# A change to a kernel

A Trainium2 kernel in raw Bass. Each change is traced through the code before it is run; then its result is given, and at the end why.

## The kernel

This version passes the check below. Parts that the changes do not touch are left out, as marked.

~~~python
from contextlib import ExitStack
import numpy as np
import concourse.bass as bass
from concourse import mybir
F32 = mybir.dt.float32
I32 = mybir.dt.int32
BF16 = mybir.dt.bfloat16
ALU = mybir.AluOpType
ACT = mybir.ActivationFunctionType
AX = mybir.AxisListType
P = 128
G = 4
UNROLL = 8
# ... lines 14 to 20 left out
def build(nc, x, src, dst, attr, weight, node_vec, time_w, time_b, Wq, bq, Wk, bk, Wv, bv, We, Wskip, bskip, W1, b1, out):
    N, C = x.shape
    E, MSG = attr.shape
    TD = time_w.shape[0]
    HEADS, CH = 2, C // 2
    KV = 2 * C + 1
    NB = -(-N // P)
    NPAD = NB * P
    TAIL = N - (NB - 1) * P
    TILES = E // P
    ST = -(-TILES // G)
# ... lines 32 to 43 stand in the diff
            return ctx.enter_context(nc.sbuf_tensor(name, shape, dt))
        def sem(name):
            return ctx.enter_context(nc.semaphore(name))
        def sems(name, n):
            return [sem(f"{name}{i}") for i in range(n)]
# ... lines 49 to 55 stand in the diff
        irow = sb("irow", [P, P])
        icol = sb("icol", [P, 1])
        ident = sb("ident", [P, P])
        ones = sb("ones", [P, P])
        zero = sb("zero", [P, 1])
# ... lines 61 to 67 left out
        earlier = sb("earlier", [P, P])
        spare = sb("spare", [P, 1])
        zrow = sb("zrow", [P, C])
        tables = sb("tables", [P, 3, COLS])
        src_t, dst_t, wt_t = (tables[:, a, :] for a in range(3))
        base_of = sb("base_of", [P, STEPS])
        fresh = sb("fresh", [P, STEPS])
        walk_i = sb("walk_i", [65, STEPS], I32)
        col_i, row_i, blk_i = (walk_i[p:p + 1, :] for p in (0, 32, 64))
# ... lines 77 to 89 stand in the diff
        feat_flat = feat[:, :, :, :].rearrange("p s g c -> p (s g c)")
        qb = sb("qb", [P, QS, C])
# ... lines 92 to 98 stand in the diff
        prod = sb("prod", [P, G * C], BF16)
        wv = sb("wv", [P, 2, G, HEADS, HB])
        alpha = sb("alpha", [P, QS, G, HEADS])
        shifted = sb("shifted", [P, 2, G, HEADS])
        junk = sb("junk", [P, 2, G * P], BF16)
        m_tile = sb("m_tile", [P, 2, HEADS])
        m_new = sb("m_new", [P, QS, HEADS])
# ... lines 106 to 119 stand in the diff
            return oh_flat[:, opening[0] - n:opening[0]]
        istep_i = view(STEPS).bitcast(I32)
        istep = view(STEPS)
        W1n = view(C)
        last_upd = view(P)
        lu_t = view(NB)
        xT = view(2 * P).rearrange("p (k n) -> p k n", k=2)
        stage = view(6 * P).rearrange("p (k a e) -> p k a e", k=2, a=3)
        RAW = (NT + 1) * P
        raw = acc[:, 0:3 * RAW].rearrange("p (a c) -> p a c", a=3)
        raw_i = acc[:, 0:3 * RAW].bitcast(I32).rearrange("p (a c) -> p a c", a=3)
        W, bias = kv_flat[:, 0:4 * C], kv_flat[:, 4 * C:8 * C]
# ... lines 132 to 137 stand in the diff
        stats = sb("stats", [P, 2, FB, 6])
        mv = sb("mv", [P, 2, FB, 2])
        std = sb("std", [P, 2, FB])
        rstd = sb("rstd", [P, 2, FB])
        banks = [ctx.enter_context(nc.psum_tensor(f"bank{i}", [P, 512], F32)) for i in range(8)]
# ... lines 143 to 147 left out
        s_iota, s_const, s_load, s_ident = sem("s_iota"), sem("s_const"), sem("s_load"), sem("s_ident")
        s_const2 = sem("s_const2")
        s_w1t, s_w1c = sem("s_w1t"), sem("s_w1c")
        s_tl = sem("s_tl")
        s_tc, s_tp, s_tw = sem("s_tc"), sem("s_tp"), sem("s_tw")
        s_last, s_cmp, s_walk, s_blk, s_tab = sem("s_last"), sem("s_cmp"), sem("s_walk"), sem("s_blk"), sem("s_tab")
        s_lu, s_lut, s_luc = sem("s_lu"), sem("s_lut"), sem("s_luc")
        s_xin, s_xlast = sems("s_xin", 2), sem("s_xlast")
        s_xt, s_xtc, s_proj, s_node, s_xsk = sem("s_xt"), sem("s_xtc"), sem("s_proj"), sem("s_node"), sem("s_xsk")
        s_nout = sems("s_nout", 2)
        s_idx, s_gather = sem("s_idx"), sems("s_gather", KS)
        s_msg, s_q = sems("s_msg", KS), sems("s_q", QS)
        s_oh, s_oht, s_ohtc, s_pen = sem("s_oh"), sem("s_oht"), sem("s_ohtc"), sem("s_pen")
        s_arg, s_ang, s_enc, s_feat, s_featc = sem("s_arg"), sem("s_ang"), sem("s_enc"), sem("s_feat"), sem("s_featc")
        s_e, s_qg, s_alpha, s_kve = sem("s_e"), sem("s_qg"), sem("s_alpha"), sem("s_kve")
        s_row, s_mx, s_mnew, s_drop = sem("s_row"), sem("s_mx"), sem("s_mnew"), sem("s_drop")
# ... lines 164 to 180 stand in the diff
        F_PARTS = 7
        HALF = (range(0, 4), range(4, FB))
        PIECE = 8
        ANG = 5
        FG = NB // FB
        def wait(eng, s, value):
            if not isinstance(value, int) or value > 0:
                eng.wait_ge(s, value)
        class Step:
            def __init__(self, i, k):
                self.i, self.k = i + k // UNROLL, k % UNROLL
                self.s = UNROLL * self.i + self.k
            def before(self, n):
                return self.s - n + 1
            def batch(self):
# ... lines 196 to 209 stand in the diff
            body(0)
            with eng.Fori(1, LOOPS - 2) as i:
# ... lines 212 to 222 stand in the diff
            if NT // 2 > 1:
                with eng.Fori(1, NT // 2) as i:
                    for k in range(2):
                        one(2 * i + k, k, P)
# ... lines 227 to 252 stand in the diff
        def _(sp):
            for a, v in enumerate((src, dst, weight)):
                to = (raw if a == 2 else raw_i)[:, a, :].rearrange("p (j e) -> p j e", e=P)
                for lo in range(0, NT, PIECE):
                    hi = min(lo + PIECE, NT)
                    sp.dma_start(to[:, lo:hi, :], v[lo * P * P:hi * P * P].rearrange("(j t e) -> t j e", t=P, e=P)).then_inc(s_tl, 16)
                sp.dma_start(to[0:TREST, NT, :], v[NT * P * P:E].rearrange("(t e) -> t e", e=P)).then_inc(s_tl, 16)
            sp.wait_ge(s_const, 1)
            sp.dma_start(last_upd[0:NB - 1, :], node_vec[0:N - TAIL].rearrange("(b n) -> b n", n=P)).then_inc(s_lu, 16)
            sp.dma_start(last_upd[NB - 1:NB, 0:TAIL], node_vec[N - TAIL:N].rearrange("(a n) -> a n", a=1)).then_inc(s_lu, 16)
            for j, (w, b) in enumerate(((Wq, bq), (Wskip, bskip), (Wk, bk), (Wv, bv))):
                sp.dma_start(W[:, j * C:(j + 1) * C], w).then_inc(s_load, 16)
                sp.dma_start(bias[:, j * C:(j + 1) * C], b.rearrange("(a c) -> a c", a=1).to_broadcast([P, C])).then_inc(s_load, 16)
# ... lines 266 to 295 left out
            sp.wait_ge(s_proj, NB)
            def step_loads(i):
                for part in part_d:
                    sp.dma_start(part[bass.ds(i * (CLEAR * P), CLEAR * P), :].rearrange("(j p) c -> p j c", p=P),
                                 zrow[:, :].unsqueeze(1).to_broadcast([P, CLEAR, C])).then_inc(s_zero, 16)
                for k in range(UNROLL):
                    st = Step(i, k)
                    row = sp.value_load(row_i[0:1, bass.ds(st.s, 1)], min_val=0, max_val=LASTBASE)
                    blk = sp.value_load(blk_i[0:1, bass.ds(st.s, 1)], min_val=0, max_val=NB - 1)
                    wait(sp, s_feat, st.before(KS))
                    sp.dma_start(feat[:, k, :, TD:TD + MSG], attr[bass.ds(row, G * P), :].rearrange("(g p) c -> p g c", p=P)).then_inc(s_msg[k], 16)
                    wait(sp, s_qg, st.before(QS))
                    sp.dma_start(qb[:, k % QS, :], q_d[bass.ds(blk * P, P), :]).then_inc(s_q[k % QS], 16)
            rounds(sp, step_loads)
# ... lines 310 to 347 stand in the diff
            sp.dma_start(out[full:full + (FB - 1) * P, :].rearrange("(j p) c -> p j c", p=P),
                         as_blocks(f_out[1])[:, 0:FB - 1, :]).then_inc(s_gout[1], 16)
            sp.dma_start(out[N - TAIL:N, :], as_blocks(f_out[1])[0:TAIL, FB - 1, :]).then_inc(s_gout[1], 16)
            sp.wait_ge(s_gout[0], 16 * (FG // 2))
            sp.wait_ge(s_gout[1], 16 * (FG // 2) + 16)
        @block.gpsimd
        def _(pool):
            pool.iota(icol_i[:, :], pattern=[[0, 1]], base=0, channel_multiplier=1).then_inc(s_iota, 1)
            pool.iota(istep_i[:, :], pattern=[[1, STEPS]], base=0, channel_multiplier=0).then_inc(s_iota, 1)
            for k in range(2):
                pool.wait_ge(s_nout[k], 48 * (FG // 2))
            pool.wait_ge(s_tab, 1)
            def take_stage(st):
                k = st.k
                col = pool.value_load(col_i[0:1, bass.ds(st.s, 1)], min_val=0, max_val=COLS - G)
# ... lines 363 to 376 left out
            def arg_stage(st):
                a, done = encodings(st), 3 * st.batch()
                pool.wait_ge(s_idx, st.s + BATCH)
                for j in range(BATCH):
                    pool.wait_ge(s_gather[st.k + j], 16 * G * st.use(KS))
                pool.tensor_tensor(rel[:, :], kv[:, st.k:st.k + BATCH, :, 2 * C].rearrange("p s g -> p (s g)"),
                                   wt[:, st.k:st.k + BATCH, :].rearrange("p s g -> p (s g)"), ALU.subtract).then_inc(s_arg, 1)
                pool.wait_ge(s_arg, done + 1)
                if not isinstance(st.s, int) or st.s >= KS:
                    pool.wait_ge(s_feat, st.s + BATCH - KS + 1)
                pool.tensor_tensor(a, rel[:, :].unsqueeze(2).to_broadcast([P, BATCH * G, TD]),
                                   wrow[:, :].unsqueeze(1).to_broadcast([P, BATCH * G, TD]), ALU.mult).then_inc(s_arg, 1)
                pool.wait_ge(s_arg, done + 2)
                pool.tensor_tensor(a, a, brow[:, :].unsqueeze(1).to_broadcast([P, BATCH * G, TD]), ALU.add).then_inc(s_arg, 1)
            def gathers(i):
                for k in range(UNROLL):
                    at(i, k, (take_stage, 1), (gather_stage, 0))
                    if k % BATCH == 0:
                        at(i, k, (arg_stage, -BATCH))
# ... lines 396 to 401 stand in the diff
                    st = Step(i, k)
                    pool.wait_ge(s_rows, st.s + 1)
                    pool.wait_ge(s_idx1, st.s + 1)
                    for g in range(G):
                        wait(pool, s_scat[g], 16 * st.s)
# ... lines 407 to 413 stand in the diff
            def table_round(j, k, n):
                pe.wait_ge(s_tc, j + 1)
                wait(pe, s_tw, j - 1)
                for a in range(3):
                    op = pe.transpose(banks[k][:, a * P:a * P + n], stage[0:n, k, a, :], ident[0:n, 0:n])
                op.then_inc(s_tp, 1)
# ... lines 420 to 430 stand in the diff
                pe.matmul(banks[3 + j][:, 0:w], ones[0:NB - 1, :], late_row[0:NB - 1, j * w:(j + 1) * w], start=True, stop=True).then_inc(s_blk, 1)
            pe.wait_ge(s_load, 16 * N_LOADS)
            pe.transpose(banks[5][:, 0:C], W1n[:, :], ident[:, :]).then_inc(s_w1t, 1)
            pe.wait_ge(s_const2, 1)
            def turned(i, n):
# ... lines 436 to 442 left out
                pe.transpose(banks[n % 2][:, 0:P], node_x[:, k, n % FB, :], ident[:, :]).then_inc(s_xt, 1)
# ... lines 444 to 491 left out
            def row_stage(st):
                r = st.k % QS
                pe.wait_ge(s_alpha, st.s + 1)
                for h in range(HEADS):
                    wait(pe, s_mx, HEADS * (st.s - 1) + h + 1)
# ... lines 497 to 499 left out
            def oht_stage(st):
                pe.wait_ge(s_oh, st.s + 1)
                wait(pe, s_ohtc, st.s)
                for g in range(G):
                    op = pe.transpose(ohT_ps[:, g * P:(g + 1) * P], oh[:, st.k, g, :], ident[:, :])
                op.then_inc(s_oht, 1)
            def body(i):
# ... lines 507 to 517 stand in the diff
                pe.wait_ge(s_woh, st.s + 1)
                pe.wait_ge(s_same, st.s + 1)
                wait(pe, s_mixc, st.s)
                for g in range(G):
                    op = pe.matmul(banks[1][:, g * P:(g + 1) * P], oh[:, r, g, :], same[:, r, g, :], start=True, stop=True)
# ... lines 523 to 545 stand in the diff
                    pe.wait_ge(s_pin[k], 16 * G * (i + 1))
                wait(pe, s_atc, u - 1)
                for b, j in enumerate(HALF[n % 2]):
                    for g in range(G):
                        op = pe.matmul(banks[2 + n % 2][:, b * P:(b + 1) * P], f_part[k][g][:, j * C:(j + 1) * C], ident[:, :],
# ... lines 551 to 567 left out
        def _(act):
# ... lines 569 to 597 left out
            def weigh_stage(st):
                act.wait_ge(s_ex, st.s + 1)
                act.wait_ge(s_kve, st.s + 1)
                for g in range(G):
                    for h in range(HEADS):
                        op = act.activation(wv[:, st.k % 2, g, h, 0:CH], kve[:, st.k % QS, g, C + h * CH:C + (h + 1) * CH], ACT.Copy,
                                            scale=wv[:, st.k % 2, g, h, CH:HB])
# ... lines 605 to 613 left out
            def ohtc_stage(st):
                r = st.k % QS
                act.wait_ge(s_oht, st.s + 1)
                wait(act, s_me, st.before(QS))
                act.activation(ohT[:, r, :], ohT_ps[:, :], ACT.Copy).then_inc(s_ohtc, 1)
            def pen_stage(st):
                act.wait_ge(s_ohtc, st.s + 1)
                wait(act, s_mx, HEADS * st.before(2))
                act.activation(penT[:, st.k % 2, :], ohT[:, st.k % QS, :], ACT.Identity, scale=BIG, bias=minus_big[:, :]).then_inc(s_pen, 1)
            def body(i):
                for k in range(UNROLL):
                    sines = [(sine_stage, 6)] if k % BATCH == 2 else []
                    at(i, k, (featc_stage, 5), (weigh_stage, 1), (keep_stage, 2), *sines, (exp_stage, 2), (ohtc_stage, 6), (pen_stage, 4))
            act.wait_ge(s_const2, 1)
            act.wait_ge(s_load, 16 * N_LOADS)
            pipeline(act, body)
# ... lines 630 to 638 stand in the diff
                wait(act, s_sum, st.before(QS))
                act.activation(mix[:, r, :], banks[1][:, :], ACT.Copy).then_inc(s_mixc, 1)
            def rows_out(st):
                act.wait_ge(s_sum, st.s + 1)
                for g in range(G):
                    wait(act, s_scat[g], 16 * st.before(KS))
# ... lines 645 to 653 stand in the diff
            def root1(g, k):
                act.wait_ge(s_gv, g + 1)
                act.activation(std[:, k, :], mv[:, k, :, 1], ACT.Sqrt, bias=eps[:, :]).then_inc(s_gsq, 1)
            def close1(i):
                for k in range(2):
                    g = 2 * i + k
                    for h in range(2):
                        u, n = 2 * g + h, len(HALF[h]) * P
                        act.wait_ge(s_at, u + 1)
                        wait(act, s_lin, u - 1)
                        act.activation(aggT[:, h, 0:n], banks[2 + h][:, 0:n], ACT.Copy).then_inc(s_atc, 1)
                    if not isinstance(i, int) or i < FG // 2 - 1:
                        load_parts(g + 2, k)
# ... lines 667 to 673 stand in the diff
            root1(FG - 1, 1)
        @block.vector
        def _(dve):
            dve.memset(zrow[:, :], 0.0)
# ... lines 678 to 685 left out
            dve.memset(dst_t[:, (ST - 1) * G:COLS], float(4 * NPAD)).then_inc(s_clear, 1)
# ... lines 687 to 693 left out
            dve.tensor_scalar(ident[:, :], irow[:, :], icol[:, 0:1], None, ALU.is_equal).then_inc(s_ident, 1)
            def table_round(j, k, n):
                wait(dve, s_tp, j - 1)
                dve.nop(nofuse=True)
                dve.tensor_copy(stage[0:n, k, 0:2, :], raw_i[0:n, 0:2, bass.ds(j * P, P)])
                dve.tensor_copy(stage[0:n, k, 2, :], raw[0:n, 2, bass.ds(j * P, P)]).then_inc(s_tc, 1)
            dve.wait_ge(s_tl, 16 * 3 * (-(-NT // PIECE) + 1))
            table_rounds(dve, table_round)
# ... lines 702 to 713 stand in the diff
            dve.tensor_scalar(late_row[:, 0:STEPS], istep[:, :], at_step[:, 0:1], None, ALU.is_gt).then_inc(s_walk, 1)
            dve.wait_ge(s_blk, 2)
            w = STEPS // 2
            for j in range(2):
                op = dve.tensor_copy(base_of[:, j * w:(j + 1) * w], banks[3 + j][:, 0:w])
            op.then_inc(s_cmp, 1)
            dve.wait_ge(s_cmp, 5)
            dve.tensor_copy(blk_i, base_of[64:65, :])
            dve.tensor_tensor(istep[:, :], istep[:, :], base_of[:, :], ALU.subtract).then_inc(s_cmp, 1)
            dve.wait_ge(s_cmp, 6)
# ... lines 724 to 726 left out
            dve.tensor_tensor(fresh[:, 1:STEPS], base_of[:, 1:STEPS], base_of[:, 0:STEPS - 1], ALU.subtract).then_inc(s_cmp, 1)
            dve.wait_ge(s_cmp, 7)
# ... lines 729 to 734 left out
            dve.tensor_scalar(brow[:, :], brow[:, :], PI / 2, None, ALU.add).then_inc(s_const2, 1)
            dve.wait_ge(s_const2, 1)
            dve.wait_ge(s_luc, 1)
            def nodes(i):
                for k in range(2):
# ... lines 740 to 743 left out
                    dve.tensor_copy(node_row[:, k, :, 4 * C], lu_t[:, bass.ds(g * FB, FB)])
                    for j in range(FB):
                        dve.wait_ge(s_proj, g * FB + j + 1)
                        dve.tensor_tensor(node_row[:, k, j, 0:4 * C], banks[6 + (k * FB + j) % 2][:, :], bias, ALU.add).then_inc(s_node, 1)
                    dve.wait_ge(s_node, (g + 1) * FB)
# ... lines 749 to 754 stand in the diff
                wait(dve, s_agg, st.before(KS))
                dve.tensor_tensor(oh[:, st.k, :, :], irow[:, :].unsqueeze(1).to_broadcast([P, G, P]),
                                  rel_dst[:, st.k, :].unsqueeze(2).to_broadcast([P, G, P]), ALU.is_equal).then_inc(s_oh, 1)
            def angle(n):
# ... lines 759 to 823 left out
            def sum_stage(st):
                k = st.k
                blk = blocks[k]
                dve.wait_ge(s_agg, st.s + 1)
                dve.wait_ge(s_keep, st.s + 1)
                wait(dve, s_acc, st.s)
# ... lines 830 to 833 left out
                op.then_inc(s_acc, 1)
# ... lines 835 to 837 left out
            def body(i):
                for k in range(UNROLL):
                    begin = [(angle(0), 7)] if k % BATCH == 1 else []
                    part = [[(angle(n), 6)] if k % BATCH == 2 else [] for n in range(ANG)]
                    at(i, k, (kve_stage, 4), *part[1], (block_stage, 0), (onehot_stage, 7), *part[2], (alpha_stage, 4), *part[3],
# ... lines 843 to 849 stand in the diff
                    dve.wait_ge(s_f[k], F_PARTS * i + 1)
                    dve.reciprocal(rden[:, k, :], den[:, k, :]).then_inc(s_f[k], 1)
                for k in range(2):
                    dve.wait_ge(s_f[k], F_PARTS * i + 2)
                    dve.tensor_tensor(f_y[k].rearrange("p (j c) -> p j c", c=CH), sums_of(2 * i + k)[:, :, 0:CH],
                                      rden[:, k, :].unsqueeze(2).to_broadcast([P, FB * HEADS, CH]), ALU.mult).then_inc(s_f[k], 1)
                for k in range(2):
                    dve.wait_ge(s_f[k], F_PARTS * i + 3)
                    dve.wait_ge(s_fin[k], 16 * i + 16)
                    dve.tensor_tensor(f_y[k], f_y[k], f_in[k], ALU.add).then_inc(s_f[k], 1)
                for k in range(2):
                    dve.wait_ge(s_f[k], F_PARTS * i + 4)
                    for j in range(FB):
                        op = dve.bn_stats(stats[:, k, j, :], as_blocks(f_y[k])[:, j, :])
                    op.then_inc(s_f[k], 1)
                for k in range(2):
                    dve.wait_ge(s_f[k], F_PARTS * i + 5)
                    dve.nop(nofuse=True)
                    for j in range(FB):
                        op = dve.bn_aggr(mv[:, k, j, :], stats[:, k, j, :])
                    op.then_inc(s_f[k], 1)
                for k in range(2):
                    dve.wait_ge(s_fsq, 2 * i + k + 1)
# ... lines 873 to 907 stand in the diff
                wait(dve, s_idx1, st.before(2))
                dve.nop(nofuse=True)
                for g in range(G):
                    op = dve.tensor_tensor_reduce(junk[:, j, g * P:(g + 1) * P], same[:, r, g, :], earlier[:, :], 1.0, 0.0, ALU.mult, ALU.add,
                                                  twins[:, j, g:g + 1])
                op.then_inc(s_twin, 1)
            def spare_stage(st):
                j = st.k % 2
                dve.wait_ge(s_twin, st.s + 1)
                dve.tensor_scalar(twins[:, j, :], twins[:, j, :], 0.0, spare[:, 0:1], ALU.is_gt, ALU.mult).then_inc(s_spare, 1)
            def place_stage(st):
                k = st.k
# ... lines 920 to 947 stand in the diff
                    j, n = HALF[h][0], len(HALF[h])
                    dve.wait_ge(s_lin, 2 * g + h + 1)
                    dve.tensor_tensor(yb[:, j:j + n, :], xin[:, j:j + n, :], as_blocks(banks[4 + h][:, 0:n * C]), ALU.add).then_inc(s_lind, 1)
                dve.wait_ge(s_lind, 2 * g + 2)
# ... lines 952 to 959 left out
            def normalize(g, i, k):
                dve.wait_ge(s_gsq, g + 1)
                dve.reciprocal(rstd[:, k, :], std[:, k, :]).then_inc(s_gr, 1)
# ... lines 963 to 997 left out
~~~

## The check

Each version is built for the chip and then run in the instruction-level simulator with its race detector on. The run must end, and the outputs must be finite and agree with the reference within bounds. A version can fail by a data race, a semaphore race, a deadlock, NaN or inf, wrong values, a read of memory that it has not written, or a refusal by the build. The simulator fills memory that was never written with NaN and refuses most reads of bytes that still belong to an earlier tile.

## Change 1, to the kernel above

~~~diff
--- before.py
+++ after.py
@@ -32,12 +32,16 @@
     LASTBASE = E - G * P
     PADT = ST * G - TILES
     STEPS = -(-(ST + NB - 1) // UNROLL) * UNROLL
-    COLS = (STEPS - NB + 1) * G
+    STEPS1 = -(-(TILES + NB - 1) // (G * UNROLL)) * UNROLL
+    PAIRS = STEPS1 * G
+    COLS = max((STEPS - NB + 1) * G, PAIRS - NB + 1)
     NT = TILES // P
     TREST = TILES - NT * P
     HB = CH + 1
     FB = 7
     assert G == 4 and C == P and NB % FB == 0 and E % P == 0 and STEPS % UNROLL == 0 and (NB // FB) % 2 == 0
+    LAST = (ST - 1) * G
+    assert LAST == TILES - 1
     ctx = ExitStack()
     with ctx:
         def sb(name, shape, dt=F32):
@@ -49,7 +53,6 @@
         q_d = nc.dram_tensor("q_scratch", (NPAD, C), F32).ap()
         kv_d = nc.dram_tensor("kv_scratch", (NPAD, KV), F32).ap()
         xs_d = nc.dram_tensor("xskip_scratch", (NPAD, C), F32).ap()
-        h_d = nc.dram_tensor("h_scratch", (NPAD, C), F32).ap()
         CLEAR = -(-(NB + 1) // (STEPS // UNROLL))
         part_d = [nc.dram_tensor(f"part_scratch{g}", (CLEAR * (STEPS // UNROLL) * P, C), F32).ap() for g in range(G)]
         icol_i = sb("icol_i", [P, 1], I32)
@@ -77,13 +80,14 @@
         thr = sb("thr", [P, 1])
         before = sb("before", [P, 1])
         at_step = sb("at_step", [P, 1])
+        before1 = sb("before1", [P, 1])
+        at_pair = sb("at_pair", [P, 1])
         acc = sb("acc", [P, NB * HEADS * HB])
         KS, QS = 8, 4
         kv = sb("kv", [P, KS, G, KV])
         kv_flat = kv[:, :, :, :].rearrange("p s g c -> p (s g c)")
         idx = sb("idx", [P, KS, G], I32)
         rel_dst = sb("rel_dst", [P, KS, G])
-        src_f = sb("src_f", [P, KS, G])
         twins = sb("twins", [P, 2, G])
         wt = sb("wt", [P, KS, G])
         feat = sb("feat", [P, KS, G, TD + MSG])
@@ -92,7 +96,8 @@
         oh = sb("oh", [P, KS, G, P])
         ohT = sb("ohT", [P, QS, G * P])
         penT = sb("penT", [P, 2, G * P])
-        featT = sb("featT", [TD + MSG, 2, G * P])
+        featT_all = sb("featT", [P, 2, G * P])
+        featT = featT_all[0:TD + MSG, :, :]
         rel = sb("rel", [P, BATCH * G])
         turns = sb("turns", [P, BATCH * G, TD])
         kve = sb("kve", [P, QS, G, 2 * C])
@@ -106,14 +111,21 @@
         m_drop = sb("m_drop", [P, QS, HEADS])
         keep = sb("keep", [P, QS, HEADS])
         same = ohT[:, :, :].rearrange("p s (g e) -> p s g e", e=P)
-        mix = kve[:, :, :, :].rearrange("p s g c -> p (s g c)")[:, 0:QS * G * P].rearrange("p (s c) -> p s c", s=QS)
-        sum_ring = kv_flat[:, 0:KS * G * C].rearrange("p (s g c) -> p s g c", s=KS, g=G)
+        kve_flat = kve[:, :, :, :].rearrange("p s g c -> p (s g c)")
+        sum_ring = kve_flat[:, 0:KS * G * C].rearrange("p (s g c) -> p s g c", s=KS, g=G)
+        col1_i, place1_i = (kv_flat[p:p + 1, 0:PAIRS].bitcast(I32) for p in (0, 64))
+        base1 = kv_flat[:, PAIRS:2 * PAIRS]
+        taken = kv_flat[:, 2 * PAIRS:2 * PAIRS + KS * 3 * G].rearrange("p (s a g) -> p s a g", s=KS, a=3)
+        ipair_i = kv_flat[:, 0:PAIRS].bitcast(I32)
+        ipair = kve_flat[:, 0:PAIRS]
         W7 = FB * C
         f_in = [feat_flat[:, j * W7:(j + 1) * W7] for j in range(2)]
-        f_y, f_out = ([kv_flat[:, KS * G * C + (2 * a + j) * W7:KS * G * C + (2 * a + j + 1) * W7] for j in range(2)] for a in range(2))
-        f_part = [[acc[:, (G * j + g) * W7:(G * j + g + 1) * W7] for g in range(G)] for j in range(2)]
+        f_y = [v[:, :, :].rearrange("p s e -> p (s e)")[:, 0:W7] for v in (penT, featT_all)]
+        f_out = [kve_flat[:, j * W7:(j + 1) * W7] for j in range(2)]
+        f_part = [[kv_flat[:, (G * j + g) * W7:(G * j + g + 1) * W7] for g in range(G)] for j in range(2)]
+        oh_flat = oh[:, :, :, :].rearrange("p s g n -> p (s g n)")
+        mix = oh_flat[:, QS * G * P:2 * QS * G * P].rearrange("p (s c) -> p s c", s=QS)
         aggT = mix[:, 0:2, :]
-        oh_flat = oh[:, :, :, :].rearrange("p s g n -> p (s g n)")
         opening = [0]
         def view(n):
             opening[0] += n
@@ -132,6 +144,7 @@
         NODE = 4 * C + 1
         node_row = kv_flat[:, 8 * C:8 * C + 2 * FB * NODE].rearrange("p (k j c) -> p k j c", k=2, j=FB)
         node_x = feat_flat[:, 0:2 * FB * C].rearrange("p (k j c) -> p k j c", k=2, j=FB)
+        late_tiles = acc[:, 3 * RAW:3 * RAW + TILES - 1]
         late_row = ohT[:, :, :].rearrange("p s e -> p (s e)")
         den = sb("den", [P, 2, FB * HEADS])
         rden = sb("rden", [P, 2, FB * HEADS])
@@ -164,17 +177,18 @@
         s_me, s_shift, s_keep, s_ex, s_wv, s_agg, s_acc = (sem("s_me"), sem("s_shift"), sem("s_keep"), sem("s_ex"),
                                                             sem("s_wv"), sem("s_agg"), sem("s_acc"))
         s_clear = sem("s_clear")
-        s_fin, s_fout = sems("s_fin", 2), sems("s_fout", 2)
+        s_fin = sems("s_fin", 2)
         s_f = sems("s_f", 2)
         s_fsq = sem("s_fsq")
         s_fdone = sem("s_fdone")
         s_zero = sem("s_zero")
         s_take1, s_woh, s_srow, s_same, s_twin, s_idx1 = (sem("s_take1"), sem("s_woh"), sem("s_srow"), sem("s_same"),
                                                           sem("s_twin"), sem("s_idx1"))
-        s_h, s_mix, s_mixc, s_sum, s_rows, s_scat = (sems("s_h", QS), sem("s_mix"), sem("s_mixc"), sem("s_sum"),
+        s_mix, s_mixc, s_sum, s_rows, s_scat = (sem("s_mix"), sem("s_mixc"), sem("s_sum"),
                                                      sem("s_rows"), sems("s_scat", G))
-        s_spare = sem("s_spare")
-        s_gin, s_pin, s_gout = sems("s_gin", 2), sems("s_pin", 2), sems("s_gout", 2)
+        s_spare, s_rel1 = sem("s_spare"), sem("s_rel1")
+        s_pair, s_left, s_pblk, s_base1, s_tab1 = sem("s_pair"), sem("s_left"), sem("s_pblk"), sem("s_base1"), sem("s_tab1")
+        s_pin, s_gout = sems("s_pin", 2), sems("s_gout", 2)
         s_at, s_atc, s_lin, s_lind = sem("s_at"), sem("s_atc"), sem("s_lin"), sem("s_lind")
         s_gb, s_gst, s_gv, s_gsq, s_gr, s_gdone = (sem("s_gb"), sem("s_gst"), sem("s_gv"), sem("s_gsq"), sem("s_gr"), sem("s_gdone"))
         N_LOADS = 13
@@ -196,14 +210,14 @@
                 return UNROLL // BATCH * self.i + self.k // BATCH
             def use(self, slots):
                 return UNROLL // slots * self.i + self.k // slots + 1
-        LOOPS = STEPS // UNROLL
-        def exists(st):
-            return not isinstance(st.s, int) or 0 <= st.s < STEPS
+        LOOPS, LOOPS1 = STEPS // UNROLL, STEPS1 // UNROLL
+        def exists(st, steps):
+            return not isinstance(st.s, int) or 0 <= st.s < steps
         def encodings(st):
             return feat[:, st.k:st.k + BATCH, :, 0:TD].rearrange("p s g c -> p (s g) c")
-        def at(i, k, *stages):
+        def at(i, k, *stages, steps=STEPS):
             for stage_of, ahead in stages:
-                if exists(Step(i, k + ahead)):
+                if exists(Step(i, k + ahead), steps):
                     stage_of(Step(i, k + ahead))
         def pipeline(eng, body):
             body(-1)
@@ -212,11 +226,11 @@
                 body(i)
             body(LOOPS - 2)
             body(LOOPS - 1)
-        def rounds(eng, body):
+        def rounds(eng, body, loops=LOOPS):
             body(0)
-            with eng.Fori(1, LOOPS - 1) as i:
+            with eng.Fori(1, loops - 1) as i:
                 body(i)
-            body(LOOPS - 1)
+            body(loops - 1)
         def table_rounds(eng, one):
             for j in range(2):
                 one(j, j, P)
@@ -227,26 +241,24 @@
             if NT % 2:
                 one(NT - 1, 0, P)
             one(NT, NT % 2, TREST)
-        assert all(min(UNROLL * r + UNROLL - 1, NB - 1) // FB <= 2 * r + 1 for r in range(FG // 2)) and FG // 2 < LOOPS - 1
-        def second_layer(eng, close, body):
-            close(0, True)
-            body(0)
-            with eng.Fori(1, FG // 2 - 1) as i:
-                close(i, True)
-                body(i)
-            close(FG // 2 - 1, False)
-            body(FG // 2 - 1)
-            with eng.Fori(FG // 2, LOOPS - 1) as i:
-                body(i)
-            body(LOOPS - 1)
+        assert LOOPS1 > 2
+        def chunks(n):
+            return [(lo, min(lo + 512, n)) for lo in range(0, n, 512)]
+        WALK_BANKS = [banks[b] for b in (0, 1, 3, 4, 5, 6, 7)]
+        assert len(chunks(TILES - 1)) <= len(WALK_BANKS) and len(chunks(PAIRS)) <= len(WALK_BANKS)
         def node_rounds(eng, body):
             body(0)
             with eng.Fori(1, FG // 2 - 1) as i:
                 body(i)
             body(FG // 2 - 1)
+        def values(engine, row, st, most):
+            _, found = nc.values_load_multi_w_load_instructions(row[0:1, bass.ds(G * st.s, G)], engines=(engine,), min_val=0, max_val=most)
+            return list(found)
         block = ctx.enter_context(nc.Block())
         def rows_of(d, g):
             return d[bass.ds(g * (FB * P), FB * P), :].rearrange("(j p) c -> p j c", p=P)
+        def h_of(g):
+            return acc[:, bass.ds(g * (FB * HEADS * HB), FB * HEADS * HB)].rearrange("p (j c) -> p j c", c=HEADS * HB)[:, :, 0:C]
         def as_blocks(v):
             return v.rearrange("p (j c) -> p j c", c=C)
         @block.sync
@@ -310,38 +322,17 @@
             sp.wait_ge(s_acc, STEPS)
             def close0_load(g, k):
                 sp.dma_start(as_blocks(f_in[k]), rows_of(xs_d, g)).then_inc(s_fin[k], 16)
-            def close0_store(g, k):
-                sp.wait_ge(s_fdone, g + 1)
-                sp.dma_start(rows_of(h_d, g), as_blocks(f_out[k])).then_inc(s_fout[k], 16)
             close0_load(0, 0)
             close0_load(1, 1)
-            def close0(i, more):
-                for k in range(2):
-                    close0_store(2 * i + k, k)
-                    if more:
-                        close0_load(2 * i + k + 2, k)
-                for k in range(2):
-                    sp.wait_ge(s_fout[k], 16 * (i + 1))
-            def block_loads(i):
-                for k in range(UNROLL):
-                    st = Step(i, k)
-                    blk = sp.value_load(blk_i[0:1, bass.ds(st.s, 1)], min_val=0, max_val=NB - 1)
-                    wait(sp, s_sum, st.before(QS))
-                    sp.dma_start(qb[:, k % QS, :], h_d[bass.ds(blk * P, P), :]).then_inc(s_h[k % QS], 16)
-            second_layer(sp, close0, block_loads)
-            for g in range(G):
-                sp.wait_ge(s_scat[g], 16 * STEPS)
-            def close1_load(g, k):
-                sp.dma_start(as_blocks(f_in[k]), rows_of(h_d, g)).then_inc(s_gin[k], 16)
+            with sp.Fori(0, FG // 2 - 1) as i:
+                for k in range(2):
+                    sp.wait_ge(s_f[k], F_PARTS * i + 4)
+                    close0_load(2 * i + k + 2, k)
             def close1_store(g, k):
                 sp.wait_ge(s_gdone, g + 1)
                 sp.dma_start(rows_of(out, g), as_blocks(f_out[k])).then_inc(s_gout[k], 16)
-            close1_load(0, 0)
-            close1_load(1, 1)
             with sp.Fori(0, FG // 2 - 1) as i:
                 for k in range(2):
-                    sp.wait_ge(s_lind, 2 * (2 * i + k + 1))
-                    close1_load(2 * i + k + 2, k)
                     close1_store(2 * i + k, k)
             close1_store(FG - 2, 0)
             sp.wait_ge(s_gdone, FG)
@@ -396,6 +387,20 @@
             take_stage(Step(0, 0))
             rounds(pool, gathers)
             arg_stage(Step(LOOPS - 1, UNROLL - BATCH))
+            pool.wait_ge(s_acc, STEPS)
+            pool.iota(ipair_i, pattern=[[P, PAIRS]], base=0, channel_multiplier=0).then_inc(s_pair, 1)
+            pool.tensor_copy(tables[:, :, LAST:LAST + 1], tables[:, :, LAST + PADT:LAST + PADT + 1]).then_inc(s_pair, 1)
+            pool.wait_ge(s_pair, 2)
+            pool.tensor_copy(ipair, ipair_i).then_inc(s_pair, 1)
+            for table, masked in ((src_t, 0.0), (dst_t, float(4 * NPAD)), (wt_t, 0.0)):
+                op = pool.memset(table[:, LAST + PADT:LAST + PADT + 1], masked)
+            op.then_inc(s_pair, 1)
+            pool.wait_ge(s_pair, 4)
+            pool.wait_ge(s_base1, 1)
+            pool.tensor_scalar(place1_i, base1[64:65, :], HEADS * HB / P, None, ALU.mult)
+            pool.tensor_tensor(ipair[0:1, :], ipair[0:1, :], base1[0:1, :], ALU.subtract).then_inc(s_pair, 1)
+            pool.wait_ge(s_pair, 5)
+            pool.tensor_scalar(col1_i, ipair[0:1, :], 1.0 / P, None, ALU.mult).then_inc(s_tab1, 1)
             pool.wait_ge(s_zero, 16 * G * LOOPS)
             def scatters(i):
                 for k in range(UNROLL):
@@ -407,7 +412,7 @@
                         pool.nop(nofuse=True)
                         pool.indirect_dma_start(part_d[g], bass.IndirectOffsetOnAxis(ap=idx[:, k, g:g + 1], axis=0),
                                                 sum_ring[:, k, g, :], None, compute_op=ALU.add).then_inc(s_scat[g], 16)
-            rounds(pool, scatters)
+            rounds(pool, scatters, LOOPS1)
         @block.tensor
         def _(pe):
             pe.wait_ge(s_ident, 1)
@@ -420,11 +425,9 @@
             table_rounds(pe, table_round)
             pe.wait_ge(s_lu, 32)
             pe.transpose(banks[2][:, 0:NB], last_upd[0:NB, :], ident[0:NB, 0:NB]).then_inc(s_lut, 1)
-            last_col = dst_t[:, G - 1:G * (ST - 1):G]
-            half = (ST - 1 + 1) // 2
             pe.wait_ge(s_tw, NT + 1)
-            pe.matmul(banks[0][:, 0:half], ident[:, P - 1:P].to_broadcast([P, P]), last_col[:, 0:half], start=True, stop=True).then_inc(s_last, 1)
-            pe.matmul(banks[1][:, 0:ST - 1 - half], ident[:, P - 1:P].to_broadcast([P, P]), last_col[:, half:ST - 1], start=True, stop=True).then_inc(s_last, 1)
+            for bank, (lo, hi) in zip(WALK_BANKS, chunks(TILES - 1)):
+                pe.matmul(bank[:, 0:hi - lo], ident[:, P - 1:P].to_broadcast([P, P]), dst_t[:, lo:hi], start=True, stop=True).then_inc(s_last, 1)
             pe.wait_ge(s_walk, 1)
             for j in range(2):
                 w = STEPS // 2
@@ -507,11 +510,14 @@
                 for k in range(UNROLL):
                     at(i, k, (feat_stage, 5), (me_stage, 2), (oht_stage, 6), (e_stage, 5), (q_stage, 5), (row_stage, 4), (sum_stage, 1))
             pipeline(pe, body)
+            pe.wait_ge(s_left, 1)
+            for bank, (lo, hi) in zip(WALK_BANKS, chunks(PAIRS)):
+                pe.matmul(bank[:, 0:hi - lo], ones[0:NB - 1, :], base1[0:NB - 1, lo:hi], start=True, stop=True).then_inc(s_pblk, 1)
             def row1_stage(st):
                 pe.wait_ge(s_take1, st.s + 1)
                 wait(pe, s_same, st.s)
                 for g in range(G):
-                    op = pe.transpose(banks[0][:, g * P:(g + 1) * P], src_f[:, st.k, g:g + 1].to_broadcast([P, P]), ident[:, :])
+                    op = pe.transpose(banks[0][:, g * P:(g + 1) * P], taken[:, st.k, 0, g:g + 1].to_broadcast([P, P]), ident[:, :])
                 op.then_inc(s_srow, 1)
             def mix_stage(st):
                 r = st.k % QS
@@ -523,23 +529,20 @@
                 op.then_inc(s_mix, 1)
             def sum1_stage(st):
                 r = st.k % QS
+                places = values(mybir.EngineType.PE, place1_i, st, (NB - 1) * HEADS * HB)
                 pe.wait_ge(s_mixc, st.s + 1)
-                pe.wait_ge(s_h[r], 16 * st.use(QS))
                 wait(pe, s_rows, st.before(2))
                 for g in range(G):
-                    op = pe.matmul(banks[2 + st.k % 2][:, g * P:(g + 1) * P], mix[:, r, g * P:(g + 1) * P], qb[:, r, :], start=True, stop=True)
+                    op = pe.matmul(banks[2 + st.k % 2][:, g * P:(g + 1) * P], mix[:, r, g * P:(g + 1) * P], acc[:, bass.ds(places[g], C)], start=True, stop=True)
                 op.then_inc(s_sum, 1)
             def body1(i):
                 for k in range(UNROLL):
-                    if exists(Step(i, k + 2)):
-                        row1_stage(Step(i, k + 2))
-                    if exists(Step(i, k + 1)):
-                        mix_stage(Step(i, k + 1))
-                    sum1_stage(Step(i, k))
+                    at(i, k, (row1_stage, 2), (mix_stage, 1), (sum1_stage, 0), steps=STEPS1)
             row1_stage(Step(0, 0))
             row1_stage(Step(0, 1))
             mix_stage(Step(0, 0))
-            rounds(pe, body1)
+            pe.wait_ge(s_fdone, FG)
+            rounds(pe, body1, LOOPS1)
             def turned_sums(i, n):
                 u, k = 4 * i + n, n // 2
                 if n % 2 == 0:
@@ -630,9 +633,23 @@
             def root0(i, k):
                 act.wait_ge(s_f[k], F_PARTS * (i + 1) - 1)
                 act.activation(std[:, k, :], mv[:, k, :, 1], ACT.Sqrt, bias=eps[:, :]).then_inc(s_fsq, 1)
-            def close0(i, more):
+            def close0(i):
                 for k in range(2):
                     root0(i, k)
+            close0(0)
+            act.wait_ge(s_pblk, len(chunks(PAIRS)))
+            for bank, (lo, hi) in zip(WALK_BANKS, chunks(PAIRS)):
+                op = act.activation(base1[:, lo:hi], bank[:, 0:hi - lo], ACT.Copy, scale=float(P))
+            op.then_inc(s_base1, 1)
+            with act.Fori(1, FG // 2) as i:
+                close0(i)
+            LEAD = 4
+            def take1(st):
+                cols = values(mybir.EngineType.Activation, col1_i, st, COLS - 1)
+                wait(act, s_idx1, st.before(KS))
+                for g in range(G):
+                    op = act.activation(taken[:, st.k, :, g:g + 1], tables[:, :, bass.ds(cols[g], 1)], ACT.Copy)
+                op.then_inc(s_take1, 1)
             def mix_stage(st):
                 r = st.k % QS
                 act.wait_ge(s_mix, st.s + 1)
@@ -645,9 +662,12 @@
                 act.activation(sum_ring[:, st.k, :, :].rearrange("p g c -> p (g c)"), banks[2 + st.k % 2][:, :], ACT.Copy).then_inc(s_rows, 1)
             def body1(i):
                 for k in range(UNROLL):
-                    at(i, k, (mix_stage, 1), (rows_out, 0))
+                    at(i, k, (mix_stage, 1), (rows_out, 0), (take1, LEAD), steps=STEPS1)
+            act.wait_ge(s_tab1, 1)
+            for k in range(LEAD):
+                take1(Step(0, k))
             mix_stage(Step(0, 0))
-            second_layer(act, close0, body1)
+            rounds(act, body1, LOOPS1)
             def load_parts(g, k):
                 for part, to in zip(part_d, f_part[k]):
                     act.dma_start(as_blocks(to), rows_of(part, g)).then_inc(s_pin[k], 16)
@@ -667,7 +687,7 @@
                     if k or not isinstance(i, int) or i:
                         root1(g - 1, 1 - k)
             for g in range(G):
-                act.wait_ge(s_scat[g], 16 * STEPS)
+                act.wait_ge(s_scat[g], 16 * STEPS1)
             for k in range(2):
                 load_parts(k, k)
             node_rounds(act, close1)
@@ -702,12 +722,12 @@
             dve.wait_ge(s_tw, NT + 1)
             dve.tensor_scalar(thr[:, :], icol[:, :], float(P), float(P), ALU.mult, ALU.add).then_inc(s_cmp, 1)
             dve.wait_ge(s_cmp, 1)
-            dve.wait_ge(s_last, 2)
-            half = (ST - 1 + 1) // 2
-            dve.tensor_scalar(late_row[:, 0:half], banks[0][:, 0:half], thr[:, 0:1], None, ALU.is_lt)
-            dve.tensor_scalar(late_row[:, half:ST - 1], banks[1][:, 0:ST - 1 - half], thr[:, 0:1], None, ALU.is_lt).then_inc(s_cmp, 1)
+            dve.wait_ge(s_last, len(chunks(TILES - 1)))
+            for bank, (lo, hi) in zip(WALK_BANKS, chunks(TILES - 1)):
+                op = dve.tensor_scalar(late_tiles[:, lo:hi], bank[:, 0:hi - lo], thr[:, 0:1], None, ALU.is_lt)
+            op.then_inc(s_cmp, 1)
             dve.wait_ge(s_cmp, 2)
-            dve.tensor_reduce(before[:, :], late_row[:, 0:ST - 1], AX.X, ALU.add).then_inc(s_cmp, 1)
+            dve.tensor_reduce(before[:, :], late_tiles[:, G - 1:G * (ST - 1):G], AX.X, ALU.add).then_inc(s_cmp, 1)
             dve.wait_ge(s_cmp, 3)
             dve.tensor_tensor(at_step[:, :], before[:, :], icol[:, :], ALU.add).then_inc(s_cmp, 1)
             dve.wait_ge(s_cmp, 4)
@@ -749,6 +769,9 @@
                     xs = node_row[:, k, :, C:2 * C]
                     dve.tensor_tensor(xs, xs, node_x[:, k, :, :], ALU.add).then_inc(s_xsk, 1)
             node_rounds(dve, nodes)
+            dve.tensor_reduce(before1[:, :], late_tiles, AX.X, ALU.add).then_inc(s_cmp, 1)
+            dve.wait_ge(s_cmp, 8)
+            dve.tensor_scalar(at_pair[:, :], before1[:, :], icol[:, 0:1], float(P), ALU.add, ALU.mult)
             dve.memset(acc[:, :], 0.0)
             def onehot_stage(st):
                 dve.wait_ge(s_idx, st.s + 1)
@@ -843,7 +866,7 @@
                        *part[4], (maximum(0), 3), (maximum(1), 3), (sum_stage, 0), (running_stage, 3), (shift_stage, 2), *begin, (drop_stage, 3))
             pipeline(dve, body)
             dve.wait_ge(s_acc, STEPS)
-            def close0(i, more):
+            def close0(i):
                 for k in range(2):
                     dve.tensor_scalar(den[:, k, :], sums_of(2 * i + k)[:, :, CH], 1e-16, None, ALU.add).then_inc(s_f[k], 1)
                 for k in range(2):
@@ -873,35 +896,33 @@
                     dve.reciprocal(rstd[:, k, :], std[:, k, :]).then_inc(s_f[k], 1)
                 for k in range(2):
                     dve.wait_ge(s_f[k], F_PARTS * i + 7)
-                    if not isinstance(i, int) or i:
-                        dve.wait_ge(s_fout[k], 16 * i)
                     for j in range(FB):
-                        op = dve.tensor_scalar(as_blocks(f_out[k])[:, j, :], as_blocks(f_y[k])[:, j, :], mv[:, k, j, 0:1], rstd[:, k, j:j + 1],
+                        op = dve.tensor_scalar(h_of(2 * i + k)[:, j, :], as_blocks(f_y[k])[:, j, :], mv[:, k, j, 0:1], rstd[:, k, j:j + 1],
                                                ALU.subtract, ALU.mult)
                     op.then_inc(s_fdone, 1)
             def sums_of(g):
                 return acc[:, bass.ds(g * (FB * HEADS * HB), FB * HEADS * HB)].rearrange("p (j c) -> p j c", c=HB)
-            def take1(st):
-                k = st.k
-                col = cols[(k - LEAD) % UNROLL]
-                wait(dve, s_idx1, st.before(KS))
-                wait(dve, s_srow, st.before(KS))
-                dve.tensor_scalar(rel_dst[:, k, :], dst_t[:, bass.ds(col, G)], base_of[:, bass.ds(st.s, 1)], None, ALU.subtract)
-                dve.tensor_copy(wt[:, k, :], wt_t[:, bass.ds(col, G)])
-                dve.tensor_copy(src_f[:, k, :], src_t[:, bass.ds(col, G)]).then_inc(s_take1, 1)
+            close0(0)
+            dve.wait_ge(s_pair, 3)
+            dve.tensor_scalar(base1, ipair, at_pair[:, 0:1], None, ALU.is_gt).then_inc(s_left, 1)
+            with dve.Fori(1, FG // 2) as i:
+                close0(i)
+            def rel_stage(st):
+                dve.wait_ge(s_take1, st.s + 1)
+                dve.tensor_tensor(rel_dst[:, st.k, :], taken[:, st.k, 1, :], base1[:, bass.ds(G * st.s, G)], ALU.subtract).then_inc(s_rel1, 1)
             def weight_stage(st):
                 k, r = st.k, st.k % QS
-                dve.wait_ge(s_take1, st.s + 1)
+                dve.wait_ge(s_rel1, st.s + 1)
                 wait(dve, s_mix, st.before(QS))
                 for g in range(G):
-                    op = dve.tensor_scalar(oh[:, r, g, :], irow[:, :], rel_dst[:, k, g:g + 1], wt[:, k, g:g + 1], ALU.is_equal, ALU.mult)
+                    op = dve.tensor_scalar(oh[:, r, g, :], irow[:, :], rel_dst[:, k, g:g + 1], taken[:, k, 2, g:g + 1], ALU.is_equal, ALU.mult)
                 op.then_inc(s_woh, 1)
             def same_stage(st):
                 k, r = st.k, st.k % QS
                 dve.wait_ge(s_srow, st.s + 1)
                 wait(dve, s_mix, st.before(QS))
                 dve.tensor_tensor(same[:, r, :, :], banks[0][:, :].rearrange("p (g e) -> p g e", e=P),
-                                  src_f[:, k, :].unsqueeze(2).to_broadcast([P, G, P]), ALU.is_equal).then_inc(s_same, 1)
+                                  taken[:, k, 0, :].unsqueeze(2).to_broadcast([P, G, P]), ALU.is_equal).then_inc(s_same, 1)
             def twin_stage(st):
                 k, r, j = st.k, st.k % QS, st.k % 2
                 dve.wait_ge(s_same, st.s + 1)
@@ -920,28 +941,19 @@
                 dve.wait_ge(s_spare, st.s + 1)
                 for g in range(G):
                     wait(dve, s_scat[g], 16 * st.before(KS))
-                dve.tensor_tensor(idx[:, k, :], src_f[:, k, :], twins[:, k % 2, :], ALU.max).then_inc(s_idx1, 1)
-            LEAD = 4
-            cols = []
-            def table_columns(first, n):
-                _, found = nc.values_load_multi_w_load_instructions(
-                    col_i[0:1, bass.ds(first, n)], engines=(mybir.EngineType.DVE,), min_val=0, max_val=COLS - G)
-                cols[:] = list(found)
+                dve.tensor_tensor(idx[:, k, :], taken[:, k, 0, :], twins[:, k % 2, :], ALU.max).then_inc(s_idx1, 1)
             def body1(i):
-                table_columns(UNROLL * i + LEAD, min(UNROLL, STEPS - UNROLL * i - LEAD) if isinstance(i, int) else UNROLL)
                 for k in range(UNROLL):
-                    at(i, k, (same_stage, 1), (spare_stage, 0), (weight_stage, 1), (place_stage, 0), (twin_stage, 1), (take1, LEAD))
-            table_columns(0, LEAD)
-            cols[:] = [None] * (UNROLL - LEAD) + cols
-            for k in range(LEAD):
-                take1(Step(0, k))
+                    at(i, k, (same_stage, 1), (spare_stage, 0), (weight_stage, 1), (place_stage, 0), (twin_stage, 1), (rel_stage, 2), steps=STEPS1)
+            dve.wait_ge(s_base1, 1)
+            rel_stage(Step(0, 0))
+            rel_stage(Step(0, 1))
             same_stage(Step(0, 0))
             weight_stage(Step(0, 0))
             twin_stage(Step(0, 0))
-            second_layer(dve, close0, body1)
+            rounds(dve, body1, LOOPS1)
             def products(g, i, k):
-                yb, xin = as_blocks(f_y[k]), as_blocks(f_in[k])
-                dve.wait_ge(s_gin[k], 16 * (i + 1))
+                yb, xin = as_blocks(f_y[k]), h_of(g)
                 dve.tensor_tensor(xin, xin, b1b[:, :].unsqueeze(1).to_broadcast([P, FB, C]), ALU.add).then_inc(s_gb, 1)
                 dve.wait_ge(s_gb, g + 1)
                 for h in range(2):
~~~

### Trace

1. Hunks in order.
 - Sizes: STEPS1, PAIRS, a larger COLS, LAST with its assert.
 - Tensors: h_d and src_f go; before1, at_pair and featT_all come. mix moves to oh slots 4..7 and sum_ring to kve. col1_i, place1_i, base1, taken and f_part go to kv_flat, f_y to penT/featT, f_out to kve, late_tiles to acc.
 - Semaphores: s_fout, s_h and s_gin go; s_rel1, s_pair, s_left, s_pblk, s_base1 and s_tab1 come.
 - Helpers: at and rounds take counts; chunks, WALK_BANKS, values and h_of appear.
 - SP loses the h stores and loads; Pool gains the table edit and pair walk; PE gains walk matmuls and reads h from acc; ACT takes base1 and take1; DVE gains rel_stage and writes h into acc.

2. Setup walk. PE writes `dst_t[:, lo:hi]` products to banks 0, 1, 3, 4, 5, 6, 7 after `pe.wait_ge(s_tw, NT + 1)`, so the table rounds have left banks 0 and 1. DVE waits `s_last` for every chunk. Are banks 3, 4 or 5 reused too early? `pe.wait_ge(s_walk, 1)` precedes them on PE, and s_walk comes from a DVE instruction after all those reads. The strided view `G - 1:G * (ST - 1):G` has ST-1 columns, and the assert makes TILES-1 = 4(ST-1), so the old sum is reproduced.

3. late_tiles starts at 3*RAW, just past raw. Its end against NB*130 depends on sizes not printed. It must live until before1 is reduced after node_rounds; in printed code the next writer of acc is the memset, and `dve.wait_ge(s_cmp, 8)` stands between the reduction and that memset. The printed s_cmp increments reach 7 before it. at_pair carries no increment, but its reader comes after `dve.wait_ge(s_acc, STEPS)`, met by later DVE instructions in the strict FIFO queue.

4. Overlay sizes. kv_flat has 8*4*257 = 8224 columns; the bank assert caps PAIRS at 3584, so 2*3584+96 = 7264 fits. kve_flat has 4*4*256 = 4096 columns and sum_ring needs 8*4*128 = 4096. f_part needs 8*896 = 7168. f_y needs 896 of 1024. mix takes 2048..4096 of oh's 4096, while weight_stage uses slots 0..3 only, 0..2048.

5. Pool's walk. s_pair: iota 1, last-tile copy 2, ipair 3, masks 4, subtraction 5. The copy from LAST+PADT is waited for at 2 before that column is masked. place1_i overwrites ipair_i's partition 64 after the wait for 4, so the int-to-float copy has finished. DVE's `s_pair, 3` covers ipair. Values: ipair is 128p, at_pair is 128(before1+n); strict is_gt counts crossed blocks, ACT scales by 128. block*128*130/128 = 130*block and (128p-128*block)/128 are exact in fp32. The largest column is PAIRS-1-(NB-1) = PAIRS-NB, within COLS. The trimmed table gives the final real tile column LAST, with masked destinations after it; (4*STEPS1) covers TILES+NB-1 pairs.

6. Is there a cycle? DVE close0(0) needs s_fsq from ACT close0(0), which needs only s_f. DVE then raises s_left after s_pair 3; PE raises s_pblk; ACT raises s_base1; Pool raises s_tab1. ACT and DVE finish their close0 loops together, with F_PARTS still 7: den, reciprocal, product, add, stats, aggr, reciprocal. s_fdone reaches FG, which PE needs. No wait points backwards.

7. Layer-two prologue: ACT takes 0..3, so s_take1 = 4. DVE does rel(0), rel(1), then same/weight/twin(0). PE row1(1) needs s_same 1, and mix(0) needs s_woh and s_same 1. Body k=0: row1(2) needs s_same 2, coming from DVE same(1), whose s_srow 2 already exists. rel(2) needs s_take1 3. At ACT k=4, take1(8) reuses slot 0 and needs s_idx1 1 from place(0). A middle trip repeats this. In the last trip, `steps=STEPS1` drops stages at or past STEPS1; PE, ACT, DVE and Pool all use LOOPS1.

8. Can take1(8) overwrite taken while tile 0 is still read? rel and weight precede place on DVE. PE's transpose precedes s_srow, then same, then place. `wait(act, s_idx1, st.before(KS))` closes slot reuse. base1 on DVE is covered by s_base1. PE's place1_i load is reached after row1's s_take1, which follows s_tab1; Pool's preceding write finished before the waited subtraction and col1_i completed.

9. PSUM reuse. ACT empties the walk banks before s_tab1 and its first take. PE rewrites bank 0 only after s_take1; bank 1 follows s_woh, and bank 3 comes later still. The first walk matmul follows s_left, hence s_acc. The Trainium skill's rule that two engines must not meet in one bank and quadrant is met by these semaphore edges.

10. h in acc. h_of(g) overwrites sums that the same group's den and product steps have already read, after `F_PARTS * i + 7`. The next trip reads other groups. PE reads 128 columns at 130*block after `pe.wait_ge(s_fdone, FG)`. The matmul takes its moving operand from SBUF and writes 512 fp32 in all to one bank, a legal form.

11. SP's f_in refill formerly followed the h store. Now `s_f[k] >= 7*i+4` covers the add reading f_in. That is enough, since bn_stats reads f_y. f_out writes come after s_lin, reached through s_pin and ACT's wait on all s_scat at 16*STEPS1, so sum_ring is no longer a DMA source. f_part loads follow those same scatters; all reads of base1, taken and place1_i lie on paths to them.

12. Removed s_gin: may products(0) add b1 into h while PE still reads h? DVE has passed only place(STEPS1-1), which implies scatters through STEPS1-9; eight steps, 32 pairs, may remain. products(0) writes blocks 0..6 and then waits s_lin 1, which follows all scatters, so later groups are ordered. The remaining pairs are the end of a monotone walk and the padding, with places normally at the last blocks. Their addresses do not meet group 0 unless the final 32 pairs reach back to block 6; with NB a multiple of 14 that needs an extreme destination distribution. The exclusion rests on addresses, not a semaphore, so a detector treating register offsets as the whole tensor would object.

13. Register offsets on PE and ACT: four per step, 32 per body, on engines that printed code did not previously load this way. The Trainium skill does not say how many registers are available; no fault follows from printed lines.

14. Weighing: no certain fault was found. The riskiest access is the in-place bias add of step 12, closed for group 0 by disjoint blocks and for later groups by `dve.wait_ge(s_lin, 2 * g + h + 1)`. Register supply and the unprinted late_tiles bound remain smaller risks. The forecast is a pass.

Verdict before the run: it passes the check (chance of passing: 71 in 100).

### Result

The version passed the check.

## Why change 1 passed

A near version failed with a data race:

~~~text
RaceCondition: Serialization hazard (Pool instruction with Q7 core 4 writing SBUF partitions 64-79 then Pool instruction with Q7 core 0 writing SBUF partitions 64-79): the earlier instruction is Pool instruction #6833 and engine Pool is only synchronized with Pool instructions through #6830 when the current instruction issues; two Q7 cores both reading, or both writing, the same 16 SBUF partitions at the same time can corrupt data and hang the Pool engine (seen on trn2 hardware). Make the Pool engine wait for the earlier instruction's completion before it issues the current one.
Earlier instruction:
[cut]
~~~

From that version to this one:

~~~diff
--- before.py
+++ after.py
@@ -252,4 +252,7 @@
                 body(i)
             body(FG // 2 - 1)
+        def values(engine, row, st, most):
+            _, found = nc.values_load_multi_w_load_instructions(row[0:1, bass.ds(G * st.s, G)], engines=(engine,), min_val=0, max_val=most)
+            return list(found)
         block = ctx.enter_context(nc.Block())
         def rows_of(d, g):
@@ -391,9 +394,11 @@
             pool.tensor_copy(ipair, ipair_i).then_inc(s_pair, 1)
             for table, masked in ((src_t, 0.0), (dst_t, float(4 * NPAD)), (wt_t, 0.0)):
-                pool.memset(table[:, LAST + PADT:LAST + PADT + 1], masked)
+                op = pool.memset(table[:, LAST + PADT:LAST + PADT + 1], masked)
+            op.then_inc(s_pair, 1)
+            pool.wait_ge(s_pair, 4)
             pool.wait_ge(s_base1, 1)
             pool.tensor_scalar(place1_i, base1[64:65, :], HEADS * HB / P, None, ALU.mult)
             pool.tensor_tensor(ipair[0:1, :], ipair[0:1, :], base1[0:1, :], ALU.subtract).then_inc(s_pair, 1)
-            pool.wait_ge(s_pair, 4)
+            pool.wait_ge(s_pair, 5)
             pool.tensor_scalar(col1_i, ipair[0:1, :], 1.0 / P, None, ALU.mult).then_inc(s_tab1, 1)
             pool.wait_ge(s_zero, 16 * G * LOOPS)
@@ -525,5 +530,5 @@
             def sum1_stage(st):
                 r = st.k % QS
-                places = [pe.value_load(place1_i[0:1, bass.ds(G * st.s + g, 1)], min_val=0, max_val=(NB - 1) * HEADS * HB) for g in range(G)]
+                places = values(mybir.EngineType.PE, place1_i, st, (NB - 1) * HEADS * HB)
                 pe.wait_ge(s_mixc, st.s + 1)
                 wait(pe, s_rows, st.before(2))
@@ -641,5 +646,5 @@
             LEAD = 4
             def take1(st):
-                cols = [act.value_load(col1_i[0:1, bass.ds(G * st.s + g, 1)], min_val=0, max_val=COLS - 1) for g in range(G)]
+                cols = values(mybir.EngineType.Activation, col1_i, st, COLS - 1)
                 wait(act, s_idx1, st.before(KS))
                 for g in range(G):
~~~

The easiest place to break was Pool's move from full-height writes to `pool.tensor_scalar(place1_i, base1[64:65, :], ...)`. With cores counted from an operand's start partition, the three `memset` calls on `table[:, ...]` start at 0, so core 4 writes partitions 64-79. `place1_i` starts at 64, so core 0 writes there.

The bytes differ, tables against `kv_flat`, but the message's rule concerns two cores on the same 16 partitions. The Trainium skill's GPSIMD page agrees that consecutive Pool instructions are no barrier between cores.

In the near version the masks carried no increment. `pool.wait_ge(s_base1, 1)` reaches back only to the `ipair` copy, through DVE's `dve.wait_ge(s_pair, 3)`. The message's "synchronized ... through #6830", with #6833 earlier and unsynchronized, fits that copy followed by three masks. The pair is likely the `wt_t` mask and the `place1_i` write, since the message names neither.

Here `op.then_inc(s_pair, 1)` on the last mask and `pool.wait_ge(s_pair, 4)` order them; each core takes the masks in order, so the last one's completion covers all three. The subtraction's wait moves to 5. The subtraction and `col1_i` start at partition 0, so core 0 serves them as it serves `place1_i`.

The trace in hindsight. Step 5 came closest: it counted "masks 4, subtraction 5" and cited the wait for 4. It credited that wait with finishing the int-to-float copy, which the `s_base1` path already covered, and missed the two-core clash that the wait prevents.

Step 12 is false in "eight steps, 32 pairs, may remain" as a bound on PE's reads of h. Eight is the bound on scatters. DVE's last `same_stage` waits for `row1_stage(STEPS1-1)`, issued on PE after `sum1_stage(STEPS1-4)`, and matmuls complete in order. So three steps, 12 pairs, can remain.

The pass settles, for this run, step 13's register doubt and step 12's detector doubt. Step 3's extent of `late_tiles` rested on sizes not printed. The chip was not run.

To carry over. When Pool work moves to an operand starting at another partition, check that a wait or an explicit drain on Pool covers every earlier Pool access to the same 16 partitions by a different core in the same direction (both reading, or both writing), even if the bytes differ.
